# A change to a kernel

A Trainium2 kernel in raw Bass. Each change is traced through the code before it is run; then its result is given, and at the end why.

## The inputs

From the reference program:

~~~python
kernel_name = 'mk_xattn_ffn_d2_seqx_r4_30d0ad'
~~~

The reference program's inputs, by name, type and shape:

~~~text
x: float32 [4, 1024, 256]
ctx_768: float32 [4, 77, 192]
L0_xattn_Wq: float32 [256, 1024]
L0_xattn_Wk: float32 [192, 1024]
L0_xattn_Wv: float32 [192, 1024]
L0_xattn_Wo: float32 [1024, 256]
L0_xattn_bo: float32 [256]
L0_ffn_gate_w: float32 [8, 256]
L0_ffn_W1: float32 [8, 384, 256]
L0_ffn_W2: float32 [8, 256, 192]
L0_ffn_Ws1: float32 [768, 256]
L0_ffn_Ws2: float32 [256, 384]
L1_xattn_Wq: float32 [256, 256]
L1_xattn_bq: float32 [256]
L1_xattn_Wk: float32 [192, 256]
L1_xattn_bk: float32 [256]
L1_xattn_Wv: float32 [192, 256]
L1_xattn_bv: float32 [256]
L1_xattn_Wo: float32 [256, 256]
L1_xattn_bo: float32 [256]
L1_xattn_ln_gamma: float32 [256]
L1_xattn_ln_beta: float32 [256]
L1_ffn_weight: float32 [256, 256]
L1_ffn_bias: float32 [256]
~~~

## The kernel

This version passes the check below. Parts that the changes do not touch are left out, as marked.

~~~python
from contextlib import ExitStack
import concourse.bass as bass
from concourse import mybir
ALU = mybir.AluOpType
ACT = mybir.ActivationFunctionType
AX_X = mybir.AxisListType.X
F32 = mybir.dt.float32
F32R = mybir.dt.float32r
BF16 = mybir.dt.bfloat16
I32 = mybir.dt.int32
ds = bass.ds
P = 128
D = 256
DC = D // P
B, N = 4, 1024
T = B * N
TB = 512
TJ = TB // P
NBLK = T // TB
BPB = N // TB
KEYS = 77
# ... lines 22 to 27 left out
HI_LO_PASSES = ((0, 0), (0, 1), (1, 0))
def f32(ap):
    return ap.bitcast(F32)
def layer_norm_stats(dve, x_tile, stats, mean_var, ready_sem):
# ... lines 32 to 35 left out
        last = dve.bn_aggr(mean_var[:, j, :], stats[:, j, :])
    last.then_inc(ready_sem, 1)
def inverse_std(gp, g, rstd, var, eps_sem, eps_count, ready_sem):
    gp.tensor_tensor(rstd[:, :], var, g["eps"][:, :], ALU.add).then_inc(eps_sem, 1)
# ... lines 40 to 46 left out
def ffn_scales(dve, limit, scale_row, amax, done):
    dve.tensor_reduce(limit[:, 0:1], amax, AX_X, ALU.max).then_inc(done, 1)
# ... lines 49 to 51 left out
    dve.reciprocal(limit[:, 0:1], limit[:, 0:1]).then_inc(done, 1)
# ... lines 53 to 55 left out
    dve.reciprocal(limit[:, 1:2], limit[:, 0:1]).then_inc(done, 1)
# ... lines 57 to 60 left out
def ffn_transpose_amax(pe, g, small, amax, done):
    pe.transpose(small[0:1, 0:P], amax[:, :], g["ident"][:, :]).then_inc(done, 1)
def ffn_spread_scales(pe, g, small, scale_row, done):
    for i in range(2):
        last = pe.transpose(small[:, P + i:P + i + 1], scale_row[:, i, :], g["ident"][0:1, 0:1])
    last.then_inc(done, 1)
H0, DH0 = HEADS, 64
INNER0 = H0 * DH0
PAIRS = INNER0 // P
HK = H0 * KEYS
PAIR_COLS = 2 * KEYS
KCH = -(-HK // P)
OUT_PARTS = ((0, 1), (1, 3), (3, KCH))
LAST_ROWS = HK - (KCH - 1) * P
BANK_HEADS = (6, 6, 4)
BANK_HEAD0 = (0, 6, 12)
TR_GROUPS = ((0, 4), (4, 4), (8, 2))
# ... lines 78 to 86 stand in the diff
    g["wo"] = [sb(f"wo{i}", [P, PAIRS, D], F32R) for i in range(2)]
    g["kT"] = sb("kT", [P, PAIRS, CK], F32)
    g["vT"] = sb("vT", [P, PAIRS, CK], F32)
    g["kbd"] = [sb(f"kbd{i}", [P, PAIRS, PAIR_COLS], F32R) for i in range(2)]
    g["vz"] = [sb(f"vz{i}", [P, PAIRS * VZ_STEP], F32R) for i in range(2)]
    g["bo0"] = sb("bo0", [P, D], F32)
    g["zeros"] = sb("zeros", [P, ZERO], F32)
    g["xn0"] = sb("xn0", [P, TJ, D], F32)
    g["xnT0"] = [sb(f"xnT0_0_{i}", [P, DC, TB], F32R) for i in range(2)]
    g["stats0"], g["mean_var0"], g["rstd0"] = sb("stats0", [P, TJ, 6], F32), sb("mean_var0", [P, TJ, 2], F32), sb("rstd0", [P, TJ], F32)
    with ExitStack() as tmp:
        t = lambda name, shape, dt: tmp.enter_context(nc.sbuf_tensor(name, shape, dt))
        sem = lambda name: tmp.enter_context(nc.semaphore(name))
        fw, fe, fq = (t(n, [P, DC, D], F32) for n in ("ffn_w", "ffn_we", "ffn_wq"))
        amax, limit, scale_row = ffn_scale_buffers(t, "w")
        ctxs = t("ctxs", [KEYS, B, CTX], F32)
# ... lines 103 to 120 left out
        K_USE, Q_USE, V_USE, X_USE = CC, CC + PAIRS, CC + PAIRS + PAIRS // 2, CC + 2 * PAIRS + PAIRS // 2
# ... lines 122 to 127 left out
        with nc.Block() as block:
            @block.sync
            def _(sp):
# ... lines 131 to 139 left out
                sp.dma_start(g["x"][:, BPB:NBLK, :, :], w["x"][1:B, :, :].rearrange("b (n p j) d -> p (b n) j d", p=P, j=TJ)).then_inc(x_in, 16)
# ... lines 141 to 146 left out
            def _(gp):
                gp.memset(g["ident"][:, :], 0.0).then_inc(ident_zero, 1)
# ... lines 149 to 163 left out
            def _(act):
                for c in range(CC):
                    act.wait_ge(ctx_mm, c + 1)
                    act.activation(ctxT[0][:, c, :], bank_of(c)[0:CP, 0:CK], ACT.Copy).then_inc(ctx_hi, 1)
                act.wait_ge(wk_in, 16)
                act.activation(wk[0][:, :, :], wks[:, :, :], ACT.Copy).then_inc(w_hi, 1)
                act.wait_ge(fqT_mm, 1)
                act.activation(g["ffn_wqT"][:, :, :], turned[:, :].rearrange("p (c o) -> p c o", c=DC), ACT.Copy).then_inc(fqT_out, 1)
                act.wait_ge(wv_in, 16)
                act.activation(wv[0][:, :, :], wvs[:, :, :], ACT.Copy).then_inc(w_hi, 1)
                for p in range(PAIRS):
                    act.wait_ge(k_mm, p + 1)
                    act.activation(g["kT"][:, p, :], bank_of(K_USE + p)[:, 0:CK], ACT.Copy).then_inc(k_out, 1)
                act.wait_ge(k_out, PAIRS)
                act.wait_ge(bd_zero, 1)
                for half in range(2):
                    dst, src = keys_diagonal(0, half)
                    act.activation(dst, src, ACT.Copy).then_inc(kbd_hi, 1)
                for a in range(PAIRS // 2):
                    act.wait_ge(wq_mm, a + 1)
                    act.activation(g["wqT"][0][:, 2 * a:2 * (a + 1), :], bank_of(Q_USE + a)[:, :].rearrange("p (a d) -> p a d", a=2),
                                   ACT.Copy, scale=DH0 ** -0.5).then_inc(wq_hi, 1)
                act.wait_ge(wo_in, 16)
                act.activation(g["wo"][0][:, :, :], wos[:, :, :], ACT.Copy).then_inc(wo_hi, 1)
                for p in range(PAIRS):
                    act.wait_ge(v_mm, p + 1)
                    act.activation(g["vT"][:, p, :], bank_of(V_USE + p)[:, 0:CK], ACT.Copy).then_inc(v_out, 1)
                    if p in (4, 5):
                        dc = p - 4
                        act.wait_ge(xT_mm, dc + 1)
                        act.activation(g["xnT0"][0][:, dc, :], bank_of(X_USE + dc)[:, :], ACT.Copy).then_inc(xT_hi, 1)
            @block.vector
            def _(dve):
                dve.wait_ge(fw_in, 16)
                dve.tensor_reduce(amax[:, 0:1], fw[:, :, :].rearrange("p c d -> p (c d)"), AX_X, ALU.max, apply_absolute_value=True).then_inc(fw_amax, 1)
# ... lines 199 to 209 left out
                dve.scalar_tensor_tensor(fq[:, :, :], fq[:, :, :], -FP8_MAX, fe[:, :, :], ALU.max, ALU.add).then_inc(fq_step, 1)
                dve.wait_ge(fq_step, 4)
                dve.tensor_tensor(fq[:, :, :], fq[:, :, :], fe[:, :, :], ALU.subtract).then_inc(fq_step, 1)
                for c in range(CC):
                    dve.wait_ge(ctx_hi, c + 1)
                    dve.tensor_tensor(ctxT[1][:, c, :], bank_of(c)[0:CP, 0:CK], f32(ctxT[0][:, c, :]),
                                      ALU.subtract).then_inc(ctx_lo, 1)
                for n, (dst, src) in enumerate(((wk, wks), (wv, wvs))):
                    dve.wait_ge(w_hi, n + 1)
                    dve.tensor_tensor(dst[1][:, :, :], src[:, :, :], f32(dst[0][:, :, :]), ALU.subtract).then_inc(w_lo, 1)
# ... lines 220 to 230 left out
                for a in range(PAIRS // 2):
                    dve.wait_ge(wq_hi, a + 1)
                    pair2 = slice(2 * a, 2 * (a + 1))
                    dve.scalar_tensor_tensor(g["wqT"][1][:, pair2, :], bank_of(Q_USE + a)[:, :].rearrange("p (a d) -> p a d", a=2),
                                             DH0 ** -0.5, f32(g["wqT"][0][:, pair2, :]), ALU.mult, ALU.subtract).then_inc(wq_lo, 1)
                dve.wait_ge(wo_hi, 1)
                dve.tensor_tensor(g["wo"][1][:, :, :], wos[:, :, :], f32(g["wo"][0][:, :, :]), ALU.subtract)
# ... lines 238 to 241 left out
            def _(pe):
# ... lines 243 to 266 left out
                for p in range(PAIRS):
                    use = K_USE + p
# ... lines 269 to 274 left out
                for a in range(PAIRS // 2):
                    pe.wait_ge(k_out, Q_USE + a - 8 - K_USE + 1)
                    for b in range(2):
                        for dc in range(DC):
                            pair = 2 * a + b
                            last = pe.transpose(bank_of(Q_USE + a)[:, b * D + dc * P:b * D + (dc + 1) * P],
                                                wqs[:, dc, pair * P:(pair + 1) * P], g["ident"][:, :])
                    last.then_inc(wq_mm, 1)
                pe.wait_ge(w_lo, 2)
                for p in range(PAIRS):
                    freed = V_USE + p - 8
                    if freed < Q_USE:
                        pe.wait_ge(k_out, freed - K_USE + 1)
                    else:
                        pe.wait_ge(wq_lo, freed - Q_USE + 1)
                    project(wv, p, V_USE + p, v_mm)
                    if p in (4, 5):
                        dc = p - 4
                        pe.wait_ge(xn_done, 1)
                        pe.wait_ge(v_out, X_USE + dc - 8 - V_USE + 1)
                        for j in range(TJ):
                            last = pe.transpose(bank_of(X_USE + dc)[:, j * P:(j + 1) * P], g["xn0"][:, j, dc * P:(dc + 1) * P], g["ident"][:, :])
# ... lines 297 to 310 stand in the diff
        sem = lambda name: ctx.enter_context(nc.semaphore(name))
        m = [sb(f"m{i}", [P, DC, HK], F32R) for i in range(2)]
        u = [sb(f"u{i}", [P, KCH, D], F32R) for i in range(2)]
        xn, stats, mean_var, rstd = g["xn0"], g["stats0"], g["mean_var0"], g["rstd0"]
        xnT = [g["xnT0"]] + [[sb(f"xnT0_{blk}_{i}", [P, DC, TB], F32R) for i in range(2)] for blk in range(1, BPB)]
        prob = [sb(f"prob{s}", [P, HK], F32) for s in range(2)]
# ... lines 317 to 326 stand in the diff
                "bd_hi", "bd_lo", "prep_mm", "prep_hi", "prep_lo", "mv_ready", "eps_done", "rstd_ready",
                "xn_ready", "bo_added", "tr_mm", "tr_hi", "tr_lo", "score_mm", "max_ready", "exp_done", "sum_done",
                "inv_ready", "prob_ready", "out_mm", "out_added"))
# ... lines 330 to 335 stand in the diff
            return slice(BANK_HEAD0[k] * KEYS, (BANK_HEAD0[k] + BANK_HEADS[k]) * KEYS)
# ... lines 337 to 343 stand in the diff
            v = g["vz"][i][r, :].rearrange("q (p w) -> q p w", w=VZ_STEP)[:, :, half * KEYS:(half + 1) * KEYS]
            return r, k, v
        def first(b):
            return isinstance(b, int) and b == 0
        def each_batch(eng, begin, batch):
            begin(0)
            with eng.Fori(0, B - 1) as it:
                batch(it, True)
            batch(B - 1, False)
        def x_tile(b, blk):
            return lambda j: g["x"][:, ds(b * BPB + blk, 1), j, :].rearrange("p a d -> p (a d)")
        with nc.Block() as block:
            @block.sync
            def _(sp):
                sp.wait_ge(g["xd_zeroed"], 16)
            @block.gpsimd
            def _(gp):
                def normalize(b, t):
                    for k in range(NB):
                        gp.wait_ge(inv_ready, b * TB_BANKS + t * NB + k + 1)
# ... lines 364 to 366 left out
                def block_rstd(b, blk):
                    gp.wait_ge(mv_ready, b * BPB + blk)
                    inverse_std(gp, g, rstd, mean_var[:, :, 1], eps_done, b * BPB + blk, rstd_ready)
                def add_bo(b, blk):
                    if blk or not first(b):
                        gp.wait_ge(xn_ready, b * BPB + blk)
                    xb = g["x"][:, ds(b * BPB + blk, 1), :, :].rearrange("p a j d -> p (a j) d")
                    gp.tensor_tensor(xb, xb, g["bo0"][:, :].unsqueeze(1).to_broadcast([P, TJ, D]), ALU.add).then_inc(bo_added, 1)
# ... lines 375 to 381 left out
                def batch(b, nxt):
                    for t in range(TILES - 2):
# ... lines 384 to 386 left out
                        if nxt and t == 4:
                            block_rstd(b + 1, 0)
                    if nxt:
                        add_bo(b + 1, 0)
                        first_tiles(b + 1)
                each_batch(gp, begin, batch)
            @block.scalar
            def _(act):
                def diagonals(b, kind):
                    for half in range(2):
                        r, *dst = diagonal(0, half)
# ... lines 398 to 410 stand in the diff
                    if k == 0 and t >= 2:
                        act.wait_ge(tr_mm, transpose_use0(b, "p", t - 2, 2) + 1)
                    elif k == 0 and not first(b):
# ... lines 414 to 420 stand in the diff
                    act.wait_ge(prep_mm, b * PREP_USES + n + 1)
# ... lines 422 to 445 stand in the diff
                        split_m(b, n)
# ... lines 447 to 469 stand in the diff
                def diagonals(b, kind):
                    for half in range(2):
                        r, *hi = diagonal(0, half)
                        r, *lo = diagonal(1, half)
                        dve.wait_ge(bd_hi, b * 4 + kind * 2 + half - 1)
                        dve.tensor_tensor(lo[kind], (g["kT"], g["vT"])[kind][r, :, ds(b * KEYS, KEYS)], f32(hi[kind]),
                                          ALU.subtract).then_inc(bd_lo, 1)
                def stats_of(b, blk):
                    layer_norm_stats(dve, x_tile(b, blk), stats, mean_var, mv_ready)
                def norm_of(b, blk):
                    dve.wait_ge(rstd_ready, b * BPB + blk)
                    for j in range(TJ):
                        last = dve.tensor_scalar(xn[:, j, :], x_tile(b, blk)(j), mean_var[:, j, 0:1], rstd[:, j:j + 1],
                                                 ALU.subtract, ALU.mult)
# ... lines 484 to 538 stand in the diff
                        split_m(b, n)
# ... lines 540 to 573 stand in the diff
            @block.tensor
# ... lines 575 to 588 stand in the diff
                    pe.wait_ge(prob_ready, b * TB_BANKS + t * NB + (2, 3, 3)[gr])
# ... lines 590 to 680 stand in the diff
E, H2 = 8, 192
NS = 2
TOP_K = 2
UP = 2 * H2
SHARED = NS * H2 // P
REST = H2 - P
REGION = T
TILES_B = T * TOP_K // P + E - 1
DUMMY_ROWS = (E - 1) * P
# ... lines 690 to 692 left out
def experts(nc, g, w, xd):
    with ExitStack() as ctx:
        sb = lambda name, shape, dt: ctx.enter_context(nc.sbuf_tensor(name, shape, dt))
        pb = lambda name: ctx.enter_context(nc.psum_tensor(name, [P, 512], F32))
# ... lines 697 to 703 left out
        xn = [sb(f"xn1_{s}", [P, TJ, D], F32) for s in range(2)]
        xnT = [[sb(f"xnT1_{s}_{i}", [P, DC, TB], F32R) for i in range(2)] for s in range(2)]
# ... lines 706 to 709 left out
        before, rank = sb("before", [P, E, E], F32), sb("rank", [P, TJ, E], F32)
# ... lines 711 to 730 left out
        py, pg = [pb(f"py{s}") for s in range(2)], [pb(f"pg{s}") for s in range(2)]
        acc = [pb(f"acc1_{s}") for s in range(2)]
        tr, pgate = pb("tr1"), pb("pgate")
# ... lines 734 to 739 left out
        s = {n: ctx.enter_context(nc.semaphore(n + "1")) for n in names}
        scattered = [ctx.enter_context(nc.semaphore(f"scattered1_{i}")) for i in range(2)]
        stage_in = [ctx.enter_context(nc.semaphore(f"stage_in1_{i}")) for i in range(STAGES)]
        xt_in = [ctx.enter_context(nc.semaphore(f"xt_in1_{i}")) for i in range(XT_BUFS)]
        stored = [ctx.enter_context(nc.semaphore(f"stored1_{i}")) for i in range(YT_BUFS)]
        LAST = NBLK - 1
        ROUTE_STEPS, SLOT_STEPS, LIST_STEPS = 7, 5, 13
# ... lines 747 to 768 left out
        def x_tile(n):
            return lambda j: g["x"][:, n, j, :]
# ... lines 771 to 780 left out
        def pe_transpose_x(pe, n, dc):
            if dc == 0:
                pe.wait_ge(s["xn_ready"], n + 1)
            if DC * n + dc:
                pe.wait_ge(s["tr_lo"], DC * n + dc)
# ... lines 786 to 788 left out
        def pe_gate(pe, n):
            pe.wait_ge(s["tr_lo"], DC * (n + 1))
# ... lines 791 to 862 left out
        def pe_tile_hidden(pe, i):
# ... lines 864 to 866 left out
            pe.transpose(pg[i % 2][:, 0:P], tile_hid[i % 2][:, 0:P], g["ident"][:, :])
            pe.transpose(pg[i % 2][0:REST, P:2 * P], tile_hid[i % 2][:, P:H2], g["ident"][:, :]).then_inc(s["hT_mm"], 1)
# ... lines 869 to 888 left out
        def act_split_x(act, n, dc):
# ... lines 890 to 892 left out
            act.activation(xnT[n % 2][0][:, dc, :], tr[:, :], ACT.Copy).then_inc(s["tr_hi"], 1)
# ... lines 894 to 899 left out
        def act_weights(act, n):
            act.wait_ge(stage_in[n % STAGES], stage_count(n))
            act.activation(piece(n, 0), staged(n), ACT.Copy).then_inc(s["w_hi"], 1)
        def act_block(act, n):
            for c in range(SHARED):
# ... lines 905 to 911 left out
                act.activation(hidT[c][0][:, :], hid[c][:, :], ACT.Copy).then_inc(s["hid_hi"], 1)
# ... lines 913 to 943 left out
            dve.tensor_tensor(xnT[n % 2][1][:, dc, :], tr[:, :], f32(xnT[n % 2][0][:, dc, :]), ALU.subtract).then_inc(s["tr_lo"], 1)
        def dve_route(dve, n):
            step = lambda k: dve.wait_ge(s["route_step"], ROUTE_STEPS * n + k)
# ... lines 947 to 963 left out
        def dve_slots(dve, n):
            step = lambda k: dve.wait_ge(s["slot_step"], SLOT_STEPS * n + k)
# ... lines 966 to 1017 left out
        def dve_list(dve):
            step = lambda k: dve.wait_ge(s["list_step"], k)
# ... lines 1020 to 1064 left out
        def dve_route_weights(dve):
            step = lambda k: dve.wait_ge(s["weight_step"], k)
# ... lines 1067 to 1098 left out
        with nc.Block() as block:
            @block.sync
            def _(sp):
# ... lines 1102 to 1147 left out
            def _(gp):
# ... lines 1149 to 1177 left out
            def _(act):
# ... lines 1179 to 1209 left out
            def _(dve):
# ... lines 1211 to 1248 left out
            def _(pe):
# ... lines 1250 to 1291 left out
PROB_BUFFERS = 4
# ... lines 1293 to 1300 left out
SUM_ROWS = [A_ROWS] * DC + [B_ROWS]
SUM_COLS = [A_SUMS] * DC + [B_SUMS]
SUM_AT = [32 * i for i in range(DC + 1)]
SUM_END = SUM_AT[-1] + SUM_COLS[-1]
def attention1_weights(nc, g, w, ctx):
# ... lines 1306 to 1315 left out
    with ExitStack() as tmp:
# ... lines 1317 to 1342 left out
        with nc.Block() as block:
            @block.sync
            def _(sp):
# ... lines 1346 to 1351 left out
                rows = ((g["bq1"], w["L1_xattn_bq"]), (g["bo1"], w["L1_xattn_bo"]), (g["gamma"], w["L1_xattn_ln_gamma"]), (g["beta"], w["L1_xattn_ln_beta"]))
# ... lines 1353 to 1357 left out
            def _(gp):
# ... lines 1359 to 1374 left out
            def _(act):
# ... lines 1376 to 1385 left out
            def _(dve):
# ... lines 1387 to 1433 left out
            def _(pe):
# ... lines 1435 to 1461 left out
def attention1(nc, g, xd):
    with ExitStack() as ctx:
        sb = lambda name, shape, dt: ctx.enter_context(nc.sbuf_tensor(name, shape, dt))
        pb = lambda name: ctx.enter_context(nc.psum_tensor(name, [P, 512], F32))
        kbd = [sb(f"kbd1_{i}", [P, DC, HH, KEYS], F32R) for i in range(2)]
        xn = sb("xn3", [P, TJ, D], F32)
        xnT = [sb(f"xnT3_{i}", [P, DC, TB], F32R) for i in range(2)]
# ... lines 1469 to 1476 left out
        prob = [sb(f"prob3_{s}", [P, TB], F32) for s in range(PROB_BUFFERS)]
# ... lines 1478 to 1482 left out
        score = [pb(f"score3_{s}") for s in range(2)]
        acc = [pb(f"acc3_{j}") for j in range(DC + 1)]
        tr, proj, wide = pb("tr3"), pb("proj3"), pb("wide3")
# ... lines 1486 to 1495 left out
        LAST = NBLK - 1
# ... lines 1497 to 1507 left out
        def x_tile(n):
            return lambda j: g["x"][:, n, j, :]
# ... lines 1510 to 1545 left out
        def pe_spread(pe, n, i):
            at, rows = slice(SUM_AT[i], SUM_AT[i] + SUM_COLS[i]), SUM_ROWS[i]
# ... lines 1548 to 1551 left out
        def pe_scores(pe, n, c):
            f, cc, rows = chunk(c)
# ... lines 1554 to 1562 left out
        def pe_values(pe, n, c):
            f, cc, rows = chunk(c)
# ... lines 1565 to 1610 left out
        def act_exp(act, n, c):
            rows = chunk(c)[2]
# ... lines 1613 to 1616 left out
        def act_raw(act, n, i):
            rows, sums = SUM_ROWS[i], SUM_COLS[i]
# ... lines 1619 to 1653 left out
            dve.tensor_tensor(dst[1][:, dc, :], tr[:, :], f32(dst[0][:, dc, :]), ALU.subtract).then_inc(s["tr_lo"], 1)
# ... lines 1655 to 1724 left out
        def dve_block(dve, n):
            nxt, nxt2, prv, prv2 = n < LAST, n + 1 < LAST, n > 0, n > 1
# ... lines 1727 to 1800 left out
        def gp_block(gp, n):
            nxt, nxt2, prv, prv2 = n < LAST, n + 1 < LAST, n > 0, n > 1
# ... lines 1803 to 1821 left out
        with nc.Block() as block:
            @block.gpsimd
            def _(gp):
# ... lines 1825 to 1840 left out
            def _(act):
# ... lines 1842 to 1861 left out
            def _(dve):
# ... lines 1863 to 1894 left out
            def _(pe):
# ... lines 1896 to 1911 left out
def quantized_ffn(nc, g, w, out):
    with ExitStack() as ctx:
        sb = lambda name, shape, dt: ctx.enter_context(nc.sbuf_tensor(name, shape, dt))
        pb = lambda name: ctx.enter_context(nc.psum_tensor(name, [P, 512], F32))
# ... lines 1916 to 1923 left out
        tr = [pb(f"ffn_tr{s}") for s in range(2)]
        acc = [pb(f"ffn_acc{s}") for s in range(4)]
# ... lines 1926 to 1933 left out
        with nc.Block() as block:
            @block.sync
            def _(sp):
# ... lines 1937 to 1943 left out
            def _(act):
# ... lines 1945 to 1968 left out
            def _(dve):
# ... lines 1970 to 2009 left out
            def _(gp):
# ... lines 2011 to 2014 left out
            def _(pe):
# ... lines 2016 to 2048 left out
        g["ident"] = sb("ident", [P, P], F32)
# ... lines 2050 to 2087 left out
~~~

## The check

Each version is built for the chip and then run in the instruction-level simulator with its race detector on. The run must end, and the outputs must be finite and agree with the reference within bounds. A version can fail by a data race, a semaphore race, a deadlock, NaN or inf, wrong values, a read of memory that it has not written, or a refusal by the build. The simulator fills memory that was never written with NaN and refuses most reads of bytes that still belong to an earlier tile. The race detector takes semaphore waits and drains, with what follows from them, as order. Queue order serves between TensorE's matmuls and transposes, except in the row-tile case below; on another engine it does not order a compute instruction's write after an earlier compute instruction's read, whatever the distance. It also counts as data races, when nothing orders them, two engines on one PSUM bank and 32-partition quadrant, reads included; two matmuls from different row tiles of one tiling mode into one bank and quadrant; and two Pool instructions in which different Q7 cores both read or both write the same 16 partitions, the cores being counted from each operand's start partition. A wait on an engine's compute instruction covers its earlier compute instructions. Most reads of SBUF or PSUM bytes last written under another tensor's name are refused, padding included.

## Change 1, to the kernel above

~~~diff
--- before.py
+++ after.py
@@ -78,9 +78,11 @@
 VZ_STEP = PAIR_COLS + P
 U_TERMS = [[p for p in range(PAIRS) if PAIR_COLS * p < P * (c + 1) and PAIR_COLS * (p + 1) > P * c]
            for c in range(KCH)]
-M_GROUPS = [(dc, p0, np) for dc in range(DC) for p0, np in ((0, 3), (3, 3), (6, 2))]
-PREP_USES = len(M_GROUPS) + KCH // 2
+M_GROUPS = [(dc, p0, np) for p0, np in ((0, 3), (3, 3), (6, 2)) for dc in range(DC)]
+U_GROUPS = KCH // 2
+PREP_USES = len(M_GROUPS) + U_GROUPS
 TILES = BPB * TJ
+SCORE_RING = 4
 def attention0_weights(nc, g, w, xd, ctx):
     sb = lambda name, shape, dt: ctx.enter_context(nc.sbuf_tensor(name, shape, dt))
     g["wqT"] = [sb(f"wqT{i}", [P, PAIRS, D], F32R) for i in range(2)]
@@ -297,14 +299,27 @@
                         last.then_inc(xT_mm, 1)
 TR_FIRST = [("p", 0, gr) for gr in range(len(TR_GROUPS))]
 TR_BEGIN = [("x", 0, dc) for dc in range(DC)] + TR_FIRST
-TR_BATCH = [use for t in range(1, TILES) for use in
-            [("p", t, gr) for gr in range(len(TR_GROUPS))] + ([("x", 1, dc) for dc in range(DC)] if t == 2 else [])] + TR_BEGIN
+def tile_transposes(t):
+    blk = {2: 1, TILES - 1: 0}.get(t)
+    uses = []
+    for gr in range(len(TR_GROUPS)):
+        uses.append(("p", t, gr))
+        if blk == 1 and gr < DC:
+            uses.append(("x", blk, gr))
+        if blk == 0 and gr == 0:
+            uses += [("x", blk, dc) for dc in range(DC)]
+    return uses
+TR_BATCH = [use for t in range(1, TILES) for use in tile_transposes(t)] + TR_FIRST
 def transpose_use0(b, *use):
     if use in TR_BEGIN:
         if isinstance(b, int) and b == 0:
             return TR_FIRST.index(use)
         return len(TR_FIRST) + len(TR_BATCH) * (b - 1) + TR_BATCH.index(use)
-    return len(TR_FIRST) + len(TR_BATCH) * b + TR_BATCH.index(use)
+    unused = DC if isinstance(b, int) and b == B - 1 and use in (("p", TILES - 1, 1), ("p", TILES - 1, 2)) else 0
+    return len(TR_FIRST) + len(TR_BATCH) * b + TR_BATCH.index(use) - unused
+def transpose_bank0(*use):
+    assert len(TR_BATCH) % 2 == 0
+    return transpose_use0(1, *use) % 2
 def attention0(nc, g):
     with ExitStack() as ctx:
         sb = lambda name, shape, dt: ctx.enter_context(nc.sbuf_tensor(name, shape, dt))
@@ -317,10 +332,11 @@
         probT = [[sb(f"probT{s}_{i}", [P, KCH, P], F32R) for i in range(2)] for s in range(2)]
         neg_max = [sb(f"neg_max{s}", [P, H0], F32) for s in range(2)]
         row_sum, row_inv = sb("row_sum", [P, H0], F32), [sb(f"row_inv{s}", [P, H0], F32) for s in range(2)]
-        score = [[ctx.enter_context(nc.psum_tensor(f"score{s}_{k}", [P, 512], F32)) for k in range(3)] for s in range(2)]
-        tr = ctx.enter_context(nc.psum_tensor("tr0", [P, 512], F32))
-        acc = ctx.enter_context(nc.psum_tensor("acc0", [P, 512], F32))
-        prep_bank = [score[n // 3][n % 3] for n in range(len(M_GROUPS))] + [score[1][n % 3] for n in range(KCH // 2)]
+        score = [ctx.enter_context(nc.psum_tensor(f"score{s}", [P, 512], F32)) for s in range(SCORE_RING)]
+        tr = [ctx.enter_context(nc.psum_tensor(f"tr0_{s}", [P, 512], F32)) for s in range(2)]
+        acc = [ctx.enter_context(nc.psum_tensor(f"acc0_{s}", [P, 512], F32)) for s in range(2)]
+        prep_bank = [score[n if n < SCORE_RING else n - 2] for n in range(len(M_GROUPS))] + [acc[n % 2] for n in range(U_GROUPS)]
+        tr_of = lambda *use: tr[transpose_bank0(*use)]
         (bd_hi, bd_lo, prep_mm, prep_hi, prep_lo, mv_ready, eps_done, rstd_ready, xn_ready, bo_added,
          tr_mm, tr_hi, tr_lo, score_mm, max_ready, exp_done, sum_done, inv_ready, prob_ready, out_mm, out_added) = (
             sem(n + "0") for n in (
@@ -330,6 +346,9 @@
         g["done_sems"] = range(g["done_sems"].start, out_added.num + 1)
         NB = len(BANK_HEADS)
         TB_BANKS = TILES * NB
+        M_USES = len(M_GROUPS)
+        def score_of(t, k):
+            return score[(NB * t + k) % SCORE_RING]
         def heads(k):
             return slice(BANK_HEAD0[k], BANK_HEAD0[k] + BANK_HEADS[k])
         def cols(k):
@@ -337,7 +356,7 @@
         def probs_of(t, k):
             return prob[t % 2][:, cols(k)].rearrange("p (h k) -> p h k", k=KEYS)
         def scores_of(t, k):
-            return score[t % 2][k][:, 0:BANK_HEADS[k] * KEYS].rearrange("p (h k) -> p h k", k=KEYS)
+            return score_of(t, k)[:, 0:BANK_HEADS[k] * KEYS].rearrange("p (h k) -> p h k", k=KEYS)
         def diagonal(i, half):
             r = slice(half * DH0, (half + 1) * DH0)
             k = g["kbd"][i][r, :, half * KEYS:(half + 1) * KEYS]
@@ -398,13 +417,13 @@
                         act.activation(dst[kind], (g["kT"], g["vT"])[kind][r, :, ds(b * KEYS, KEYS)], ACT.Copy).then_inc(bd_hi, 1)
                 def split_x(b, blk, dc):
                     act.wait_ge(tr_mm, transpose_use0(b, "x", blk, dc) + 1)
-                    act.activation(xnT[blk][0][:, dc, :], tr[:, :], ACT.Copy).then_inc(tr_hi, 1)
+                    act.activation(xnT[blk][0][:, dc, :], tr_of("x", blk, dc)[:, :], ACT.Copy).then_inc(tr_hi, 1)
                 def split_p(b, t, gr):
                     c0, n = TR_GROUPS[gr]
                     act.wait_ge(tr_mm, transpose_use0(b, "p", t, gr) + 1)
                     if t >= 2 or not first(b):
                         act.wait_ge(out_mm, b * TILES + t - 1)
-                    act.activation(probT[t % 2][0][:, c0:c0 + n, :], tr[:, 0:n * P].rearrange("p (c q) -> p c q", q=P),
+                    act.activation(probT[t % 2][0][:, c0:c0 + n, :], tr_of("p", t, gr)[:, 0:n * P].rearrange("p (c q) -> p c q", q=P),
                                    ACT.Copy).then_inc(tr_hi, 1)
                 def exps(b, t, k):
                     act.wait_ge(max_ready, b * TB_BANKS + t * NB + k + 1)
@@ -414,7 +433,7 @@
                         act.wait_ge(tr_mm, transpose_use0(b - 1, "p", TILES + t - 2, 2) + 1)
                     for n, h in enumerate(range(BANK_HEAD0[k], BANK_HEAD0[k] + BANK_HEADS[k])):
                         last = act.activation(prob[t % 2][:, h * KEYS:(h + 1) * KEYS],
-                                              score[t % 2][k][:, n * KEYS:(n + 1) * KEYS], ACT.Exp,
+                                              score_of(t, k)[:, n * KEYS:(n + 1) * KEYS], ACT.Exp,
                                               bias=neg_max[t % 2][:, h:h + 1])
                     last.then_inc(exp_done, 1)
                 def split_m(b, n):
@@ -422,24 +441,26 @@
                     dc, p0, np = M_GROUPS[n]
                     act.activation(m[0][:, dc, p0 * PAIR_COLS:(p0 + np) * PAIR_COLS], prep_bank[n][:, 0:np * PAIR_COLS],
                                    ACT.Copy).then_inc(prep_hi, 1)
-                def split_u(b):
-                    for n in range(len(M_GROUPS), PREP_USES):
-                        act.wait_ge(prep_mm, b * PREP_USES + n + 1)
-                        c = 2 * (n - len(M_GROUPS))
-                        act.activation(u[0][:, c:c + 2, :], prep_bank[n][:, :].rearrange("p (c d) -> p c d", d=D),
-                                       ACT.Copy).then_inc(prep_hi, 1)
-                def step(b, t, bs, ts):
-                    split_p(b, t, 0)
-                    split_p(b, t, 1)
-                    exps(bs, ts, 0)
-                    split_p(b, t, 2)
-                    exps(bs, ts, 1)
-                    exps(bs, ts, 2)
+                def split_u(b, q):
+                    n, c = M_USES + q, 2 * q
+                    act.wait_ge(prep_mm, b * PREP_USES + n + 1)
+                    act.activation(u[0][:, c:c + 2, :], prep_bank[n][:, :].rearrange("p (c d) -> p c d", d=D),
+                                   ACT.Copy).then_inc(prep_hi, 1)
+                def step(b, t, bs, ts, turn=False):
+                    for k in range(NB):
+                        split_p(b, t, k)
+                        if turn and k < DC:
+                            split_x(b, 1, k)
+                        exps(bs, ts, k)
                 def first_tiles(b):
                     for k in range(NB):
                         exps(b, 0, k)
-                    split_u(b)
-                    step(b, 0, b, 1)
+                    split_u(b, 0)
+                    split_u(b, 1)
+                    for k in range(NB):
+                        split_p(b, 0, k)
+                        exps(b, 1, k)
+                        split_u(b, 2 + k)
                 def begin(b):
                     diagonals(b, 1)
                     for n in range(len(M_GROUPS)):
@@ -447,23 +468,25 @@
                     first_tiles(b)
                 def batch(b, nxt):
                     for t in range(TILES - 2):
-                        step(b, t + 1, b, t + 2)
-                        if t == 1:
-                            for dc in range(DC):
-                                split_x(b, 1, dc)
+                        step(b, t + 1, b, t + 2, t == 1)
                         if nxt and t in (2, 3):
                             diagonals(b + 1, t - 2)
-                    for k in range(NB):
-                        split_p(b, TILES - 1, k)
-                        if nxt:
-                            split_m(b + 1, k)
                     if nxt:
+                        split_m(b + 1, 0)
+                        split_m(b + 1, 1)
+                        split_p(b, TILES - 1, 0)
+                        split_m(b + 1, 2)
+                        split_m(b + 1, 3)
                         split_x(b + 1, 0, 0)
-                        split_m(b + 1, 3)
+                        split_x(b + 1, 0, 1)
+                        split_p(b, TILES - 1, 1)
+                        split_p(b, TILES - 1, 2)
                         split_m(b + 1, 4)
-                        split_x(b + 1, 0, 1)
                         split_m(b + 1, 5)
                         first_tiles(b + 1)
+                    else:
+                        for k in range(NB):
+                            split_p(b, TILES - 1, k)
                 each_batch(act, begin, batch)
             @block.vector
             def _(dve):
@@ -484,55 +507,64 @@
                     last.then_inc(xn_ready, 1)
                 def split_x(b, blk, dc):
                     dve.wait_ge(tr_hi, transpose_use0(b, "x", blk, dc) + 1)
-                    dve.tensor_tensor(xnT[blk][1][:, dc, :], tr[:, :], f32(xnT[blk][0][:, dc, :]), ALU.subtract).then_inc(tr_lo, 1)
+                    dve.tensor_tensor(xnT[blk][1][:, dc, :], tr_of("x", blk, dc)[:, :], f32(xnT[blk][0][:, dc, :]), ALU.subtract).then_inc(tr_lo, 1)
                 def split_p(b, t, gr):
                     c0, n = TR_GROUPS[gr]
                     dve.wait_ge(tr_hi, transpose_use0(b, "p", t, gr) + 1)
-                    dve.tensor_tensor(probT[t % 2][1][:, c0:c0 + n, :], tr[:, 0:n * P].rearrange("p (c q) -> p c q", q=P),
+                    dve.tensor_tensor(probT[t % 2][1][:, c0:c0 + n, :], tr_of("p", t, gr)[:, 0:n * P].rearrange("p (c q) -> p c q", q=P),
                                       f32(probT[t % 2][0][:, c0:c0 + n, :]), ALU.subtract).then_inc(tr_lo, 1)
                 def maxima(b, t, k):
                     dve.wait_ge(score_mm, b * TB_BANKS + t * NB + k + 1)
                     dve.tensor_reduce(neg_max[t % 2][:, heads(k)], scores_of(t, k), AX_X, ALU.max, negate=True).then_inc(max_ready, 1)
-                def sums(b, t, banks=range(NB)):
-                    for k in banks:
-                        dve.wait_ge(exp_done, b * TB_BANKS + t * NB + k + 1)
-                        dve.tensor_reduce(row_sum[:, heads(k)], probs_of(t, k), AX_X, ALU.add).then_inc(sum_done, 1)
-                        dve.wait_ge(sum_done, b * TB_BANKS + t * NB + k + 1)
-                        dve.reciprocal(row_inv[t % 2][:, heads(k)], row_sum[:, heads(k)]).then_inc(inv_ready, 1)
+                def sums(b, t, k):
+                    dve.wait_ge(exp_done, b * TB_BANKS + t * NB + k + 1)
+                    dve.tensor_reduce(row_sum[:, heads(k)], probs_of(t, k), AX_X, ALU.add).then_inc(sum_done, 1)
+                    dve.wait_ge(sum_done, b * TB_BANKS + t * NB + k + 1)
+                    dve.reciprocal(row_inv[t % 2][:, heads(k)], row_sum[:, heads(k)]).then_inc(inv_ready, 1)
                 def split_m(b, n):
                     dve.wait_ge(prep_hi, b * PREP_USES + n + 1)
                     dc, p0, np = M_GROUPS[n]
                     c = slice(p0 * PAIR_COLS, (p0 + np) * PAIR_COLS)
                     dve.tensor_tensor(m[1][:, dc, c], prep_bank[n][:, 0:np * PAIR_COLS], f32(m[0][:, dc, c]),
                                       ALU.subtract).then_inc(prep_lo, 1)
-                def split_u(b):
-                    for n in range(len(M_GROUPS), PREP_USES):
-                        dve.wait_ge(prep_hi, b * PREP_USES + n + 1)
-                        c = 2 * (n - len(M_GROUPS))
-                        dve.tensor_tensor(u[1][:, c:c + 2, :], prep_bank[n][:, :].rearrange("p (c d) -> p c d", d=D),
-                                          f32(u[0][:, c:c + 2, :]), ALU.subtract).then_inc(prep_lo, 1)
+                def split_u(b, q):
+                    n, c = M_USES + q, 2 * q
+                    dve.wait_ge(prep_hi, b * PREP_USES + n + 1)
+                    dve.tensor_tensor(u[1][:, c:c + 2, :], prep_bank[n][:, :].rearrange("p (c d) -> p c d", d=D),
+                                      f32(u[0][:, c:c + 2, :]), ALU.subtract).then_inc(prep_lo, 1)
                 def add_out(b, t):
                     blk, j = divmod(t, TJ)
                     dve.wait_ge(out_mm, b * TILES + t + 1)
                     if j == 0:
                         dve.wait_ge(bo_added, b * BPB + blk + 1)
-                    dve.tensor_tensor(x_tile(b, blk)(j), acc[:, 0:D], x_tile(b, blk)(j), ALU.add).then_inc(out_added, 1)
-                def step(b, t, bs, ts):
+                    dve.tensor_tensor(x_tile(b, blk)(j), acc[t % 2][:, 0:D], x_tile(b, blk)(j), ALU.add).then_inc(out_added, 1)
+                def step(b, t, bs, ts, turn=False):
                     for k in range(NB):
+                        maxima(bs, ts, k)
+                        if k:
+                            sums(bs, ts, k - 1)
                         split_p(b, t, k)
-                        maxima(bs, ts, k)
-                        if k == 1:
-                            sums(bs, ts, range(1))
+                        if turn and k < DC:
+                            split_x(b, 1, k)
+                    sums(bs, ts, NB - 1)
                 def first_tiles(b, ended):
                     for k in range(NB):
                         maxima(b, 0, k)
+                    sums(b, 0, 0)
+                    sums(b, 0, 1)
                     if not first(b):
                         add_out(ended, TILES - 1)
-                    sums(b, 0)
-                    split_u(b)
+                    sums(b, 0, 2)
                     stats_of(b, 1)
-                    step(b, 0, b, 1)
-                    sums(b, 1, range(1, NB))
+                    split_u(b, 0)
+                    maxima(b, 1, 0)
+                    split_u(b, 1)
+                    for k in range(NB):
+                        split_p(b, 0, k)
+                        if k + 1 < NB:
+                            maxima(b, 1, k + 1)
+                        sums(b, 1, k)
+                        split_u(b, 2 + k)
                 def begin(b):
                     diagonals(b, 1)
                     for n in range(len(M_GROUPS)):
@@ -540,34 +572,33 @@
                     first_tiles(b, None)
                 def batch(b, nxt):
                     for t in range(TILES - 2):
-                        step(b, t + 1, b, t + 2)
-                        if t == 1:
-                            split_x(b, 1, 0)
-                        sums(b, t + 2, range(1, NB))
+                        step(b, t + 1, b, t + 2, t == 1)
                         add_out(b, t)
                         if t == 0:
                             norm_of(b, 1)
-                        if t == 1:
-                            split_x(b, 1, 1)
                         if nxt and t in (2, 3):
                             diagonals(b + 1, t - 2)
                         if nxt and t == 4:
                             stats_of(b + 1, 0)
                         if nxt and t == 5:
                             norm_of(b + 1, 0)
-                    for k in range(NB):
-                        split_p(b, TILES - 1, k)
-                        if nxt:
-                            split_m(b + 1, k)
                     if nxt:
+                        split_m(b + 1, 0)
+                        split_m(b + 1, 1)
+                        split_p(b, TILES - 1, 0)
+                        split_m(b + 1, 2)
+                        split_m(b + 1, 3)
                         split_x(b + 1, 0, 0)
-                        split_m(b + 1, 3)
+                        split_x(b + 1, 0, 1)
+                        split_p(b, TILES - 1, 1)
+                        split_p(b, TILES - 1, 2)
+                        add_out(b, TILES - 2)
                         split_m(b + 1, 4)
-                        split_x(b + 1, 0, 1)
                         split_m(b + 1, 5)
-                        add_out(b, TILES - 2)
                         first_tiles(b + 1, b)
                     else:
+                        for k in range(NB):
+                            split_p(b, TILES - 1, k)
                         add_out(b, TILES - 2)
                         add_out(b, TILES - 1)
                 each_batch(dve, begin, batch)
@@ -575,14 +606,14 @@
             def _(pe):
                 def free_tr(b, *use):
                     n = transpose_use0(b, *use)
-                    if not first(n):
-                        pe.wait_ge(tr_lo, n)
+                    if not (isinstance(n, int) and n < 2):
+                        pe.wait_ge(tr_lo, n - 1)
                 def transpose_x(b, blk, dc):
                     if dc == 0:
                         pe.wait_ge(xn_ready, b * BPB + blk)
                     free_tr(b, "x", blk, dc)
                     for j in range(TJ):
-                        last = pe.transpose(tr[:, j * P:(j + 1) * P], xn[:, j, dc * P:(dc + 1) * P], g["ident"][:, :])
+                        last = pe.transpose(tr_of("x", blk, dc)[:, j * P:(j + 1) * P], xn[:, j, dc * P:(dc + 1) * P], g["ident"][:, :])
                     last.then_inc(tr_mm, 1)
                 def transpose_p(b, t, gr):
                     c0, nch = TR_GROUPS[gr]
@@ -590,91 +621,108 @@
                     free_tr(b, "p", t, gr)
                     for c in range(c0, c0 + nch):
                         w = min(P, HK - c * P)
-                        last = pe.transpose(tr[0:w, (c - c0) * P:(c - c0 + 1) * P], prob[t % 2][:, c * P:c * P + w], g["ident"][:, :])
+                        last = pe.transpose(tr_of("p", t, gr)[0:w, (c - c0) * P:(c - c0 + 1) * P], prob[t % 2][:, c * P:c * P + w], g["ident"][:, :])
                     last.then_inc(tr_mm, 1)
                 def scores(b, t, k):
                     blk, j = divmod(t, TJ)
-                    if t >= 2:
-                        pe.wait_ge(exp_done, b * TB_BANKS + (t - 2) * NB + k + 1)
-                    elif k == 0:
-                        pe.wait_ge(prep_lo, b * PREP_USES + (len(M_GROUPS), PREP_USES)[t])
+                    i = NB * t + k
+                    if i >= SCORE_RING:
+                        pe.wait_ge(exp_done, b * TB_BANKS + i - SCORE_RING + 1)
+                    elif t == 0:
+                        pe.wait_ge(prep_lo, b * PREP_USES + DC * (k + 1))
                     if j == 0 and k == 0 and (blk or not first(b)):
                         pe.wait_ge(tr_lo, transpose_use0(b, "x", blk, DC - 1) + 1)
                     for n, (i, w) in enumerate(HI_LO_PASSES):
                         for dc in range(DC):
-                            last = pe.matmul(score[t % 2][k][:, 0:BANK_HEADS[k] * KEYS], xnT[blk][i][:, dc, j * P:(j + 1) * P],
+                            last = pe.matmul(score_of(t, k)[:, 0:BANK_HEADS[k] * KEYS], xnT[blk][i][:, dc, j * P:(j + 1) * P],
                                              m[w][:, dc, cols(k)], start=(n == 0 and dc == 0), stop=(n == 2 and dc == DC - 1))
                     last.then_inc(score_mm, 1)
                 def merge_m(b, n):
                     if n == 0 and not first(b):
                         pe.wait_ge(bd_lo, b * 4)
-                    if not first(b):
-                        pe.wait_ge(exp_done, (b - 1) * TB_BANKS + (TILES - 2) * NB + n + 1)
+                    if n >= SCORE_RING:
+                        pe.wait_ge(prep_lo, b * PREP_USES + n - 1)
+                    elif not first(b):
+                        pe.wait_ge(exp_done, b * TB_BANKS - SCORE_RING + n + 1)
                     dc, p0, np = M_GROUPS[n]
                     for p in range(p0, p0 + np):
                         for q, (i, k) in enumerate(HI_LO_PASSES):
                             last = pe.matmul(prep_bank[n][:, (p - p0) * PAIR_COLS:(p - p0 + 1) * PAIR_COLS],
                                              g["wqT"][i][:, p, dc * P:(dc + 1) * P], g["kbd"][k][:, p, :], start=(q == 0), stop=(q == 2))
                     last.then_inc(prep_mm, 1)
-                def merge_u(b):
-                    pe.wait_ge(bd_lo, b * 4 + 2)
-                    for n in range(len(M_GROUPS), PREP_USES):
-                        pe.wait_ge(prep_lo, b * PREP_USES + n - 2)
-                        for a in range(2):
-                            c = 2 * (n - len(M_GROUPS)) + a
-                            terms = [(p, i, k) for p in U_TERMS[c] for i, k in HI_LO_PASSES]
-                            for q, (p, i, k) in enumerate(terms):
-                                last = pe.matmul(prep_bank[n][:, a * D:(a + 1) * D], g["vz"][i][:, P * (c + p):P * (c + p + 1)],
-                                                 g["wo"][k][:, p, :], start=(q == 0), stop=(q == len(terms) - 1))
-                        last.then_inc(prep_mm, 1)
+                def merge_u(b, q):
+                    n = M_USES + q
+                    if q == 0:
+                        pe.wait_ge(bd_lo, b * 4 + 2)
+                    if q >= 2:
+                        pe.wait_ge(prep_lo, b * PREP_USES + n - 1)
+                    elif not first(b):
+                        pe.wait_ge(out_added, b * TILES - 1 + q)
+                    for a in range(2):
+                        c = 2 * q + a
+                        terms = [(p, i, k) for p in U_TERMS[c] for i, k in HI_LO_PASSES]
+                        for m, (p, i, k) in enumerate(terms):
+                            last = pe.matmul(prep_bank[n][:, a * D:(a + 1) * D], g["vz"][i][:, P * (c + p):P * (c + p + 1)],
+                                             g["wo"][k][:, p, :], start=(m == 0), stop=(m == len(terms) - 1))
+                    last.then_inc(prep_mm, 1)
                 def outputs(b, t, chunks=range(KCH)):
                     if chunks[0] == 0:
                         pe.wait_ge(tr_lo, transpose_use0(b, "p", t, len(TR_GROUPS) - 1) + 1)
-                        if t >= 1 or not first(b):
-                            pe.wait_ge(out_added, b * TILES + t)
+                        if t == 0:
+                            pe.wait_ge(prep_lo, (b + 1) * PREP_USES)
+                        elif t >= 2:
+                            pe.wait_ge(out_added, b * TILES + t - 1)
                     for c in chunks:
                         rows = min(P, HK - c * P)
                         for q, (i, k) in enumerate(HI_LO_PASSES):
-                            last = pe.matmul(acc[:, 0:D], probT[t % 2][i][0:rows, c, :], u[k][0:rows, c, :],
+                            last = pe.matmul(acc[t % 2][:, 0:D], probT[t % 2][i][0:rows, c, :], u[k][0:rows, c, :],
                                              start=(c == 0 and q == 0), stop=(c == KCH - 1 and q == 2))
                     if chunks[-1] == KCH - 1:
                         last.then_inc(out_mm, 1)
-                def step(b, t, bs, ts, outputs_part=None):
+                def step(b, t, turn):
                     for k in range(NB):
+                        scores(b, t + 1, k)
                         transpose_p(b, t, k)
-                        scores(bs, ts, k)
-                        if outputs_part:
-                            outputs_part(k)
+                        if turn and k < DC:
+                            transpose_x(b, 1, k)
+                        outputs(b, t - 1, range(*OUT_PARTS[k]))
                 def first_tiles(b, ended):
                     for k in range(NB):
                         scores(b, 0, k)
                     if not first(b):
                         outputs(ended, TILES - 1)
-                    merge_u(b)
-                    step(b, 0, b, 1)
+                    merge_u(b, 0)
+                    scores(b, 1, 0)
+                    merge_u(b, 1)
+                    for k in range(NB):
+                        transpose_p(b, 0, k)
+                        if k + 1 < NB:
+                            scores(b, 1, k + 1)
+                        merge_u(b, 2 + k)
                 def begin(b):
                     for n in range(len(M_GROUPS)):
                         merge_m(b, n)
                     first_tiles(b, None)
                 def batch(b, nxt):
                     for t in range(TILES - 2):
-                        step(b, t + 1, b, t + 2, lambda k: outputs(b, t, range(*OUT_PARTS[k])))
-                        if t == 1:
-                            for dc in range(DC):
-                                transpose_x(b, 1, dc)
-                    for k in range(NB):
-                        transpose_p(b, TILES - 1, k)
-                        if nxt:
-                            merge_m(b + 1, k)
+                        step(b, t + 1, t == 1)
                     if nxt:
+                        merge_m(b + 1, 0)
+                        merge_m(b + 1, 1)
+                        transpose_p(b, TILES - 1, 0)
+                        merge_m(b + 1, 2)
+                        merge_m(b + 1, 3)
                         transpose_x(b + 1, 0, 0)
-                        merge_m(b + 1, 3)
+                        transpose_x(b + 1, 0, 1)
+                        outputs(b, TILES - 2)
+                        transpose_p(b, TILES - 1, 1)
+                        transpose_p(b, TILES - 1, 2)
                         merge_m(b + 1, 4)
-                        transpose_x(b + 1, 0, 1)
                         merge_m(b + 1, 5)
-                        outputs(b, TILES - 2)
                         first_tiles(b + 1, b)
                     else:
+                        for k in range(NB):
+                            transpose_p(b, TILES - 1, k)
                         outputs(b, TILES - 2)
                         outputs(b, TILES - 1)
                 each_batch(pe, begin, batch)
~~~

### Trace

1. The diff, in order.
   - `M_GROUPS` becomes p0-major, and `U_GROUPS` and `SCORE_RING = 4` are new.
   - `TR_BATCH` is rebuilt from `tile_transposes`; `transpose_use0` gains `unused`; `transpose_bank0` is new.
   - PSUM: six score banks, one tr and one acc become four score, two tr and two acc. `prep_bank` is remapped and `score_of` added.
   - ACT: `split_x`, `split_p` and `exps` use the new banks; `split_u(b, q)` goes one group at a time; step, first_tiles and the tail are reordered.
   - DVE: the same splits, `sums(b, t, k)` per bank, `add_out` on `acc[t % 2]`, new orders.
   - PE: new waits in `free_tr`, `scores`, `merge_m`, `merge_u` and `outputs`, and new orders.

2. Constants. TILES = 8, NB = 3, TB_BANKS = 24, HK = 1232, KCH = 10, U_GROUPS = 5, M_USES = 6, PREP_USES = 11. PSUM uses 4 + 2 + 2 = 8 banks, each 2 KiB, which is all eight.

3. Transpose numbering. `TR_BATCH` holds 21 p uses, two x uses at tile 2, two at tile 7, and three in `TR_FIRST`: 28, so the assert holds. PE issues tile 2 as p0, x0, p1, x1, p2, and the tail as p(7,0), x0, x1, p(7,1), p(7,2); both match the list. ACT and DVE have the same order. In the last batch the x uses are absent. p(7,1) and p(7,2) then drop by DC = 2, which gives the right counts and leaves the bank parity unchanged. In the Fori, b is symbolic and every batch adds 28, so the static bank is right. `("x", 0, dc)` with integer b = 0 is never looked up: `scores` guards with `blk or not first(b)`.

4. Is a tr bank overwritten early? Use n waits `tr_lo >= n - 1`, which means use n-2, in the same bank, has been read by DVE, and DVE itself followed ACT through `tr_hi`. Uses 0 and 1 need no wait. Closed.

5. p(t,2) writes only 80 rows of its second chunk, while ACT reads all 128 partitions. Does the new second bank hold unwritten bytes there? p(0,2) is use 2, bank 0; use 0, p(0,0), filled all 512 columns of that bank on all 128 partitions under the same name. Later uses find their bank written too. The stale rows stay out of the matmul through `0:rows`. Closed.

6. The score ring. Tile t bank k takes (3t+k) % 4, and 24 % 4 = 0, so batches agree. `scores` at i >= 4 waits for exp_done count 24b+i-3, which is the exp of i-4; that exp followed its maximum through `max_ready`. Scores(0,k) wait prep_lo 2, 4, 6. Heads 0-5 are pairs 0-2, groups 0 and 1; heads 6-11 are groups 2 and 3; the rest are groups 4 and 5. Bank 2 was last filled by n = 4, within 6. Scores(1,0), i = 3, has no wait of its own; bank 3 was last n = 5, and PE already waited for 6 at scores(0,2). `i` is overwritten by the pass loop only after its use. Closed.

7. `merge_m`. n = 4 waits prep_lo 11b+3, so group 2 has left score[2]; n = 5 waits 11b+4. For n < 4, exp_done 24b-3+n is i = 20+n of the former batch, the last user of bank n. The overwrite of m by ACT follows prep_mm, hence the earlier scores(b,7) on PE. Closed.

8. The acc banks. U groups go to acc 0, 1, 0, 1, 0. q = 0 waits out_added 8b-1 (tile 6, acc[0]); q = 1 waits 8b (tile 7, acc[1]); q >= 2 waits 11b+5+q, which is the read of group q-2. Outputs at t = 0 wait for all 11 prep_lo, which covers t = 1 as well. t >= 2 waits 8b+t-1, the add of tile t-2. u is overwritten after outputs(ended, 7), which precedes `merge_u(b, 0)` on PE. The loop name `m` in `merge_u` shadows a buffer not used there. Closed.

9. Does the reordered `sums` leave row_sum unordered? DVE program order does not order the reduce after the earlier reciprocal's read. In a step, `sums(bs, ts, 0)` follows split_p(t,0). That hangs from tr_hi, tr_mm and prob_ready count 2, and Pool passes a bank only after its inv_ready. Banks 0 and 1 of tile t are thus ordered. sums for 1 and 2 follow split_p(t,1), which needs count 3. In first_tiles, sums(1,0) follows split_p(0,0), and sums(0,·) follow split_p(7,2). row_inv and neg_max, two buffers each, close by the same chain. The prob_ready increments of `normalize` are left out; its inv_ready wait is printed.

10. Could a ring of waits form in a middle step (tile τ)? Scores(τ+1,k) need exps up to (τ,1), done in the previous step. Transpose p(τ,k) needs sums of tile τ, also earlier. p(τ,2) needs DVE split_p(τ,0), which lies behind maxima(τ+1,0) only. Outputs(τ-1) need tr_lo of the previous step and add_out(τ-3). ACT split_p(τ) needs out_mm of τ-2. With `turn`, x(1,0) needs p(1,2) read, and p(2,1) needs p(2,0) read; both are earlier on all queues.

11. The tail. p(7,0) needs normalize of tile 7, fed by DVE's sums(7,2) at t = 5. x(0,1) waits for p(7,0) on DVE, after m0 and m1 only. p(7,1) waits for x(0,0). add_out(6) needs outputs(6), issued before p(7,1). first_tiles: merge_u1 needs add_out(ended,7), which on DVE lies behind sums(0,1); those need scores issued earlier. DVE split_u(2+k) follows sums(1,k). sums(1,k) needs exps(1,k), issued by ACT before split_u(2+k), and PE scores(1,k) were issued before that merge_u. No cycle appears. Pool's first_tiles body is left out; stats_of(b,1) on DVE waits on no normalization of its batch, so it does not depend on Pool's order there.

12. Layer norm. norm_of(b,1) rewrites xn after split_x(b,0,1), and norm_of(b+1,0) after split_x(b,1,1); each follows PE's transposes. stats_of(b,1), now before the U splits, rewrites mean_var after norm_of(b,0), ordered through xn_ready and those splits. xnT is rewritten after tr_mm, behind all scores of its last use. diagonals at t = 2 and 3 follow every split_m and split_u of the batch, and bd_lo 4b and 4b+2 still fit. Closed.

13. The accumulation groups. The skill page on PSUM warns that a new first matmul clears the bits of its whole bank. Outputs split over three parts share acc[t%2] with no other group meanwhile, since the interleaved scores and transposes have other banks. The two halves of a U bank run one after the other. Order closes here too.

14. Weighing. No fault was found. The riskiest new access is scores(1,0) into score[3] without a wait, closed by the prep_lo wait of 6 at scores(0,2); next is the row_sum reuse, closed by the prob_ready chain. The forecast is a pass, with the left-out Pool lines as the remaining doubt.

Verdict before the run: it passes the check (chance of passing: 89 in 100).

### Result

The version passed the check. It also gave the right result on a Trainium2 chip.

## Why change 1 passed

A near version deadlocked:

~~~text
DeadlockException: Deadlock detected!
simulate(): machine quiescent with 13 timeline(s) still parked — deadlock:
  Core 0: DVE waits for ACT, ACT waits for PE, PE waits for DVE.
  The program has branches, so an instruction said to be still to come may never run.
  Core 0: DVE is stuck at I-2122 (TensorTensor, kernel.py:515): tr_hi0 (Sem152) is 108 and must be >= 110. ACT I-1302 (Activation, kernel.py:427) would add 1, but comes 1 instruction after I-1301, where ACT is stuck; 1 more instruction would add to it.
[cut]
~~~

From that version to this one:

~~~diff
--- before.py
+++ after.py
@@ -304,11 +304,9 @@
     uses = []
     for gr in range(len(TR_GROUPS)):
-        if blk is not None and gr == 1 and blk == 0:
-            uses.append(("x", blk, 0))
         uses.append(("p", t, gr))
         if blk == 1 and gr < DC:
             uses.append(("x", blk, gr))
-        if blk == 0 and gr == 1:
-            uses.append(("x", blk, 1))
+        if blk == 0 and gr == 0:
+            uses += [("x", blk, dc) for dc in range(DC)]
     return uses
 TR_BATCH = [use for t in range(1, TILES) for use in tile_transposes(t)] + TR_FIRST
@@ -318,5 +316,6 @@
             return TR_FIRST.index(use)
         return len(TR_FIRST) + len(TR_BATCH) * (b - 1) + TR_BATCH.index(use)
-    return len(TR_FIRST) + len(TR_BATCH) * b + TR_BATCH.index(use)
+    unused = DC if isinstance(b, int) and b == B - 1 and use in (("p", TILES - 1, 1), ("p", TILES - 1, 2)) else 0
+    return len(TR_FIRST) + len(TR_BATCH) * b + TR_BATCH.index(use) - unused
 def transpose_bank0(*use):
     assert len(TR_BATCH) % 2 == 0
@@ -480,6 +479,6 @@
                         split_m(b + 1, 3)
                         split_x(b + 1, 0, 0)
+                        split_x(b + 1, 0, 1)
                         split_p(b, TILES - 1, 1)
-                        split_x(b + 1, 0, 1)
                         split_p(b, TILES - 1, 2)
                         split_m(b + 1, 4)
@@ -591,8 +590,8 @@
                         split_m(b + 1, 3)
                         split_x(b + 1, 0, 0)
+                        split_x(b + 1, 0, 1)
                         split_p(b, TILES - 1, 1)
+                        split_p(b, TILES - 1, 2)
                         add_out(b, TILES - 2)
-                        split_x(b + 1, 0, 1)
-                        split_p(b, TILES - 1, 2)
                         split_m(b + 1, 4)
                         split_m(b + 1, 5)
@@ -715,7 +714,7 @@
                         merge_m(b + 1, 3)
                         transpose_x(b + 1, 0, 0)
+                        transpose_x(b + 1, 0, 1)
+                        outputs(b, TILES - 2)
                         transpose_p(b, TILES - 1, 1)
-                        outputs(b, TILES - 2)
-                        transpose_x(b + 1, 0, 1)
                         transpose_p(b, TILES - 1, 2)
                         merge_m(b + 1, 4)
~~~

The place that could most easily break is the last batch, where no next block is transposed, although `TR_BATCH` still lists `("x", 0, 0)` and `("x", 0, 1)` under tile 7. By the code, the counts for b = 3 start at 3 + 28·3 = 87. p(7,0) has index 20, so it waits for 108.

In the near version the list runs p0, x0, p1, x1, p2. p(7,1) has index 22, so ACT and DVE wait for 110 on `tr_mm` and `tr_hi`, but only 109 transposes can have been issued. The message shows DVE's `TensorTensor` with `tr_hi0` at 108 and needing 110, and ACT parked just before the activation that would add one. PE is likely at p(7,2), use 111, waiting for `tr_lo` 110, which closes the cycle.

Here `unused = DC if ... b == B - 1 ...` subtracts the two absent uses. p(7,1) becomes 87 + 23 - 2 = 108 and waits for 109; p(7,2) becomes 109, and its `free_tr` needs `tr_lo` 108, which p(7,0) supplies. Moving both x uses ahead of p(7,1), in the list and on all three engines, makes the drop an even 2. The bank fixed by `transpose_bank0` at b = 1 therefore still matches; a drop of 1 for p(7,1) would have flipped its parity (not run).

The trace in hindsight. The forecast was right. Step 3 decided it: it noticed that the x uses are absent in the last batch, that p(7,1) and p(7,2) drop by 2, and that parity survives.

Step 11 is false where it says "p(7,0) needs normalize of tile 7, fed by DVE's sums(7,2)": `(2, 3, 3)[gr]` asks for count 2 at gr 0, so sums(7,1) suffices, as step 9 had said. The order it argued for still holds.

Step 11 also left the last batch's tail untraced, the very place where the near version hung.

Steps 9, 11 and 12 lean on left-out Pool and layer-norm lines; the pass settles those doubts for the simulator, and the chip's right result is reported apart.

To carry over. When semaphore counts come from a position in a static list, check the batch that skips some listed uses: unless the skipped increments are made in another way, later counts must drop by the number skipped, and if a bank is fixed by the parity of the list position while each use waits only for the one two before it, that number must be even.
